# A change to a kernel

A Trainium2 kernel in Tile. Each change is traced through the code before it is run; then its result is given, and at the end why.

## The inputs

The reference program's inputs, by name, type and shape:

~~~text
x: float32 [16, 112, 256]
ctx_1024: float32 [16, 375, 256]
L0_xattn_Wq: float32 [256, 256]
L0_xattn_bq: float32 [256]
L0_xattn_Wk: float32 [256, 256]
L0_xattn_bk: float32 [256]
L0_xattn_Wv: float32 [256, 256]
L0_xattn_bv: float32 [256]
L0_ffn_w_router: float32 [256, 8]
L0_ffn_w_gating: float32 [256, 8]
L0_ffn_w_gate: float32 [8, 256, 1024]
L0_ffn_w_up: float32 [8, 256, 1024]
L0_ffn_w_down: float32 [8, 1024, 256]
~~~

## The kernel

This version passes the check below. Parts that the changes do not touch are left out, as marked.

~~~python
from contextlib import ExitStack
import concourse.bass as bass
import concourse.tile as tile
from concourse import mybir
from concourse.masks import make_identity
from concourse._compat import with_exitstack
F32 = mybir.dt.float32
FR = mybir.dt.float32r
AF = mybir.ActivationFunctionType
ALU = mybir.AluOpType
ET = mybir.EngineType
AX = mybir.AxisListType
PSUM = bass.MemoryType.PSUM
X_A11, X_A12, X_A22, X_S1, X_S2, X_S3, X_S4 = range(7)
# ... lines 15 to 24 left out
class Line:
# ... lines 26 to 30 left out
        self.uses = {}
# ... lines 32 to 34 left out
    def op(self, eng, cost, pri, emit, reads=(), writes=(), new=(), waits=(), kb=0, port=False):
        n = len(self.ops)
        if not isinstance(eng, tuple):
            eng, cost, go = (eng,), (cost,), emit
            emit = lambda e: go()
        deps = set()
        for k in reads:
            deps.update(self.writers[k])
        for k in waits:
            deps.update(self.uses[k])
        writes = tuple(writes) + tuple(x[1] for x in new)
        for k in tuple(reads) + writes:
            self.uses.setdefault(k, []).append(n)
        for k in writes:
            self.writers.setdefault(k, []).append(n)
        self.ops.append((eng, cost, pri, emit, deps, tuple(new), kb, port or eng == ("POOL",)))
        return n
    def run(self):
        ops = self.ops
        end, on, free = {}, {}, {}
        left = set(range(len(ops)))
        line = []
# ... lines 57 to 75 left out
        while left:
            ready = {}
            for n in left:
                engs, costs, pri, emit, deps, new, kb, port = ops[n]
# ... lines 80 to 107 left out
            kb, new, port = ops[n][6], ops[n][5], ops[n][7]
# ... lines 109 to 120 left out
        for at, n in sorted(line):
            ops[n][3](on[n])
        self.on = on
# ... lines 124 to 142 left out
):
    nc = tc.nc
    P = 128
    B, TQ, D = x.shape
    TK = cx.shape[1]
    E, _, FF = w_gate.shape
    KC = D // P
    NJ = FF // (2 * P)
    NT = B * TQ
    KT = 125
    NK = TK // KT
    G = 4
    GT = G * TQ
    NH = 2
    HT = NT // NH
    HB = B // NH
    N = HT // 2
    NTT = HT // P
    SCALE = 1.0 / 16.0
    EPS = 1e-5
    out_f = out.rearrange("b t d -> (b t) d")
    cpool = ctx.enter_context(tc.tile_pool(name="const", bufs=1))
    fpool = ctx.enter_context(tc.tile_pool(name="ffn", bufs=2))
    spool = ctx.enter_context(tc.tile_pool(name="small", bufs=3))
    pspool = ctx.enter_context(tc.tile_pool(name="ps", bufs=1, space=PSUM))
    ctx.enter_context(tc.manual_schedule(engines={ET.PE, ET.DVE, ET.Activation, ET.Pool}))
    V, GP = nc.vector, nc.gpsimd
    PASSES = ((0, 0), (0, 1), (1, 0))
    def f(t):
        return t.bitcast(F32)
    def psum(tag, name):
        return pspool.tile([P, 512], F32, tag=tag, name=name)
# ... lines 175 to 182 left out
    def buf(tag, shape, name, dtype=F32):
        if tag in AHEAD:
            fpool.tile([P, AHEAD.pop(tag)], F32, tag=f"ahead_{tag}", name=f"ahead_{tag}", bufs=1)
        return fpool.tile(shape, dtype, tag=tag, name=name, bufs=BUFS[tag])
# ... lines 187 to 193 left out
    warm = cpool.tile([P, G], F32, name="warm")
    ones = cpool.tile([1, P], F32, name="ones")
    nc.vector.memset(ones, 1.0)
    xs_hi = [[cpool.tile([P, N], FR, name=f"xs_hi{h}{i}") for i in range(7)] for h in range(NH)]
    xs_lo = [[cpool.tile([P, N], FR, name=f"xs_lo{h}{i}") for i in range(7)] for h in range(NH)]
    pairs = [(h, b, min(2, NTT - 2 * b)) for h in range(NH) for b in range((NTT + 1) // 2)]
    accs = {(h, b): cpool.tile([P, n, D], F32, name=f"acc{h}{b}") for h, b, n in pairs}
    acc = [accs[h, b][:, i, :] for h, b, n in pairs for i in range(n)]
    cw = cpool.tile([P, NT // P, E], F32, name="cw")
    r_sb = cpool.tile([P, KC], F32, name="r_sb")
# ... lines 204 to 245 stand in the diff
        nc.gpsimd.tensor_sub(xs_lo[h][i][:, c0:c1], block_x(h, i, c0, c1), f(xs_hi[h][i][:, c0:c1]))
    steps = [(e, h, j, m) for e in range(E) for h in range(NH) for j in range(NJ) for m in range(2)]
    PER = 2 * NJ
    NW = E * PER
    wts = {}
# ... lines 251 to 254 left out
    def load_raw(k):
        e, i = divmod(k, PER)
        j, m = divmod(i, 2)
        fs = slice(2 * j * P, (2 * j + 2) * P)
        raw = buf("raw", [P, 4, P], f"raw{k}")
# ... lines 260 to 264 left out
    def load_rawd(q):
        e, j = divmod(q, NJ)
        fs = slice(2 * j * P, (2 * j + 2) * P)
        rawds[q] = buf("rawd", [P, 2, D], f"rawd{q}")
        nc.sync.dma_start(rawds[q], w_down[e, fs, :].rearrange("(s p) d -> p s d", p=P))
    def load_t(k):
        b12, b11, b22, b21 = (raws[k][:, i, :] for i in range(4))
        tt = buf("tt", [P, 4, P], f"tt{k}")
        t1, t2, t3, t4 = (tt[:, i, :] for i in range(4))
        nc.gpsimd.tensor_sub(t1, b12, b11)
        nc.gpsimd.tensor_sub(t3, b22, b12)
        nc.gpsimd.tensor_sub(t2, b22, t1)
        nc.gpsimd.tensor_sub(t4, b21, t2)
# ... lines 278 to 289 stand in the diff
            nc.gpsimd.tensor_sub(wts[k][1][:, d], w, f(wts[k][0][:, d]))
    def load_d(q, *parts):
        for part in parts or (0, 1):
            if part == 0:
                t = buf("d", [P, 2, 2, D], f"wd{q}", FR)
                wds[q] = (t[:, 0], t[:, 1])
                nc.scalar.copy(t[:, 0], rawds[q])
            else:
                nc.gpsimd.tensor_sub(wds[q][1], rawds[q], f(wds[q][0]))
# ... lines 299 to 305 stand in the diff
            if i < EARLY:
                continue
            n = i - 2
            if i > EARLY:
                plan(n - 2, "raw", k)
        else:
            n = 2 * PER * (e - 1) + PER + (2, 4, 6, 7, 8, 10, 12, 13)[i]
# ... lines 313 to 331 stand in the diff
    def down_group():
        n, h, q, fi, t, hs, first, last = downs.pop(0)
        e = q // NJ
# ... lines 335 to 338 left out
        if opening:
            gather(t // 2)
            bk_[t // 2] = psum(f"D{t // 2}", f"pd{h}_{e}_{t // 2}")
        pd = bk_[t // 2][:, (t % 2) * D : (t % 2 + 1) * D]
# ... lines 343 to 350 left out
    def gather(bank, some=False):
# ... lines 352 to 366 left out
    def prod(n, ps, i, start, stop):
        e, h, j, m = steps[n]
        w_ = wts[e * PER + 2 * j + m]
        xi, wi = PROD[i]
        for s, (w, a) in enumerate(PASSES):
            nc.tensor.matmul(
                ps, w_[w][:, wi, :], (xs_hi, xs_lo)[a][h][xi],
                start=(start and s == 0), stop=(stop and s == 2), skip_group_check=True,
            )
    KEEP = 7
    def unwritten(d):
        n, _, _, fi, t = d[:5]
        halves = ((0,), (0, 1), (1,))[(t > 2) + (t > 3)]
        return n == newest[0] and any(f"hlo{T}{1 - fi}" in carry for T in halves)
    newest = [None]
    owed = [0]
    def fill(k, old_only=False):
        owed[0] += k
        while owed[0] and len(downs) > KEEP and not unwritten(downs[0]) and not (
            old_only and downs[0][0] == newest[0]
        ):
            down_group()
            owed[0] -= 1
        if len(downs) <= KEEP:
            owed[0] = 0
    sg = {}
    def tmp(tag, n):
        return buf(tag, [P, N], f"{tag}_{n}")
    def silu(n, blk, src, own=True):
        s = src if own else tmp("s", f"{n}s{blk[0]}")
        nc.scalar.activation(s, src, AF.Silu)
        sg[blk] = s
    carry = {}
    def finish(*names):
        for name in names:
            if name in carry:
                carry.pop(name)()
    def parts(hid, blk):
        T, F = blk
        return [t[:, T * N : (T + 1) * N] for t in hid[F]]
    def keep_hidden(hid, blk):
        hi, lo = parts(hid, blk)
        s = sg[blk]
        nc.scalar.copy(hi, s)
        carry["hlo%d%d" % blk] = lambda: nc.vector.tensor_sub(lo, s, f(hi))
    waiting = []
    def offer(n=1):
        while n and waiting:
            try:
                next(waiting[0])
                n -= 1
# ... lines 418 to 424 stand in the diff
            for k in hi_now:
                load_hi(k, part)
        hid = None
        if n % 2:
            hid = [
                (buf("hhi", [P, HT], f"hhi{n}_{F}", FR), buf("hlo", [P, HT], f"hlo{n}_{F}", FR)) for F in range(2)
            ]
        return hi, hid
    def leave(hid, blk):
        hi, lo = parts(hid, blk)
        s = sg[blk]
        carry["hhi%d%d" % blk] = lambda: nc.scalar.copy(hi, s)
# ... lines 437 to 479 stand in the diff
        hi, hid = begin(n)
        pa, pb, pc = (psum(t, f"p{t}{n}")[:, :N] for t in "ABC")
        if up:
            gather(2)
            gather(3)
        offer()
        prod(n, pa, 1, True, False)
        nc.scalar.copy(pb, pa)
        offer()
        prod(n, pc, 5, True, False)
        p5 = tmp("v1", f"{n}p5")
        nc.scalar.copy(p5, pc)
        finish("fourth")
# ... lines 493 to 509 stand in the diff
            hide((0, 0), pa)
            hi(1)
# ... lines 512 to 521 stand in the diff
        offer()
        prod(n, pe, 7, False, False)
        if up:
            keep_hidden(hid, (0, 0))
        else:
            silu(n, (0, 1), c12)
        c22 = tmp("s", f"{n}c22")
        nc.vector.tensor_add(c22, p5, pe)
        offer()
        if up:
            hide((0, 1), c12)
# ... lines 533 to 544 left out
        def fourth():
            prod(n, pe, 4, False, True)
            if up:
                hide((1, 0), pe)
                leave(hid, (1, 0))
            else:
                silu(n, (1, 0), pe, False)
        carry["fourth"] = fourth
    def queue_downs(n, hid):
        e, h, j, m = steps[n]
        order = [(0, t) for t in range(3)] + [(1, t) for t in range(NTT)] + [(0, t) for t in range(3, NTT)]
        if n == len(steps) - 1:
            order = [(F, t) for t in (0, 2, 4, 1, 3, 5, 6) for F in range(2)]
        seen = set()
        for F, t in order:
            last = j == NJ - 1 and t in seen
            seen.add(t)
# ... lines 562 to 568 stand in the diff
    banks_of = {}
    def copy_on(e, out, src):
        if e == "ACT":
            nc.scalar.copy(out, src)
        else:
            nc.vector.tensor_copy(out, src)
    EITHER = ("ACT", "DVE")
    def bank(key, shape):
        if key not in banks_of:
            name = "_".join(str(x) for x in key)
            banks_of[key] = psum(line.home[key], f"ps_{name}")
        return shaped(banks_of[key], shape)
    def own(bufs, key):
        return bufs[line.home[key] % len(bufs)]
    def many(name, *shape):
        return cpool.tile([P, *shape], F32, name=name)
    stx, mvx = many("stx", B, nc.vector.BN_STATS_DIM), many("mvx", B, nc.vector.BN_AGGR_DIM)
    st1, mv1 = many("st1", B, nc.vector.BN_STATS_DIM), many("mv1", B, nc.vector.BN_AGGR_DIM)
    rsx, nmx, rs1, nm1, cs = (many(n, B) for n in ("rsx", "nmx", "rs1", "nm1", "cs"))
    low, total = (many(n, B) for n in ("low", "total"))
    def load(pri, kb, emit, key, new=(), queue="SP"):
        op(queue, 0.45, pri, emit, writes=(key,), new=new, kb=kb)
    def row(queue, t, v):
        queue.dma_start(t[:1], v.rearrange("(o d) -> o d", o=1))
    def weight(queue, t, w):
        queue.dma_start(t, w.rearrange("(c p) d -> p c d", p=P))
# ... lines 595 to 613 stand in the diff
    def ctx_loaded(b):
        op("SP", 0.85, b - 3.5, lambda: load_ctx(b), new=(("ctx", ("ctx", b)),), kb=375)
    WARM = 7
    def idle():
        t = psum("A", "idle")
        for _ in range(WARM):
            nc.tensor.matmul(t, zero[:, :P], zero, start=True, stop=True)
    op("PE", 0.43 * WARM + 1.2, -50, idle)
    x_loaded(0)
    load(-19, 256, lambda: weight(nc.scalar, wn[:, 0], Wq), "wn0", queue="ACT")
    load(-18, 256, lambda: weight(nc.sync, wn[:, 1], Wk), "wn1")
    load(-17, 1, lambda: row(nc.scalar, b_b[:, 0], bq), "bq0", queue="ACT")
    load(-17, 1, lambda: row(nc.scalar, b_b[:, 1], bk), "bk0", queue="ACT")
    load(-17, 1, lambda: row(nc.scalar, bv_b, bv), "bv0", queue="ACT")
    op("ACT", 1.5, -16, lambda: nc.scalar.activation(warm, nhalf, AF.Exp), writes=("exp",))
    ctx_loaded(0)
    ctx_loaded(1)
    load(-1.9, 256, lambda: weight(nc.sync, wv, Wv), "wv")
# ... lines 632 to 638 stand in the diff
        op("PE", 0.45, pri, lambda: nc.tensor.matmul(bank(k, [P, D]), ones, t[:1], start=True, stop=True),
           reads=(name + "0",), new=(("bank", k),))
        op("ACT", 0.38, pri, lambda: nc.scalar.copy(t, bank(k, [P, D])), reads=(k,), writes=(name,))
    spread("bk", b_b[:, 1], -15)
    spread("bq", b_b[:, 0], -14)
    spread("bv", bv_b, -13)
    def turn_bias():
        for j in range(KC):
            nc.tensor.transpose(bank(("bkb",), [P, D])[:, j * P : (j + 1) * P], b_b[:, 1, j * P : (j + 1) * P], ident)
    op("PE", 0.22, -12, turn_bias, reads=("bk",), new=(("bank", ("bkb",)),))
    op("ACT", 0.38, -5, lambda: nc.scalar.copy(bkb.rearrange("p k q -> p (k q)"), bank(("bkb",), [P, D])),
       reads=(("bkb",),), writes=("bkb",))
# ... lines 651 to 694 left out
    op("PE", 0.87, -5, key_bias, reads=("bkb", ("wT", 0, 0), ("wT", 0, 1)), new=(("bank", ("vb",)),))
    op("DVE", 0.42, -5,
       lambda: nc.vector.tensor_scalar_mul(v_b, bank(("vb",), [P, D]), SCALE), reads=(("vb",),), writes=("v",))
    op("ACT", 0.63, 0, lambda: nc.scalar.copy(wv_hi, wv), reads=("wv",), writes=("wvh",))
    op("POOL", 1.27, 0, lambda: nc.gpsimd.tensor_sub(wv_lo, wv, f(wv_hi)), reads=("wv", "wvh"), writes=("wvb",))
    xn_t = {}
# ... lines 701 to 710 stand in the diff
            k = (g, part[0])
            for i in part:
                op("DVE", 0.62, pri, lambda i=i: stats(i), reads=("x0" if g + part[0] == 0 else ("xg", g),),
                   writes=(("st", *k),))
            op("DVE", 0.18, pri,
               lambda of=of: nc.vector.tensor_scalar_add(rsx[:TQ, of], mvx[:TQ, of, 1], EPS),
               reads=(("st", *k),), writes=(("va", *k),))
            op("POOL", 0.55 + 0.165 * (len(part) - 1), pri,
               lambda of=of, n=len(part): nc.gpsimd.tensor_tensor(
                   rsx[:TQ, of], rsx[:TQ, of], nhalf[:TQ, :n], op=ALU.pow),
               reads=(("va", *k),), writes=(("rs", *k),))
            op("DVE", 0.22, pri,
               lambda of=of: nc.vector.scalar_tensor_tensor(
                   nmx[:TQ, of], mvx[:TQ, of, 0], -1.0, rsx[:TQ, of], op0=ALU.mult, op1=ALU.mult),
               reads=(("rs", *k),), writes=[("nm", g, i) for i in part], port=True)
        def norm(i):
            if i % 2 == 0:
                xn_t[g, i // 2] = buf("tt", [TQ, 2, D], f"xn{g}_{i}")
# ... lines 729 to 740 stand in the diff
            key = ("xn", g, i // 2)
            by_dve = g == 0 and i % 2
            reads = [("nm", g, i), "x0" if g == 0 and i < 2 else ("xg", g)]
            if i % 2:
                reads.append(("xno", g, i // 2))
            elif i:
                reads.append(("xno", g, 0))
            elif g:
                reads.append(("xnd", g - 1))
            op("DVE" if by_dve else "ACT", 0.43 if by_dve else 0.55, pri, lambda i=i: norm(i), reads=reads,
               writes=((key,) if i % 2 else (("xno", g, i // 2),)) + (("xnd", g),),
# ... lines 752 to 758 stand in the diff
                nc.tensor.transpose(
                    bank(("xT", g, k), [P, GT])[:, i * TQ : (i + 1) * TQ],
                    xn_t[g, i // 2][:, i % 2, k * P : (k + 1) * P], ident[:TQ, :TQ],
                )
        for k in range(KC):
            op("PE", 0.4, pri, lambda k=k: turn(k), reads=(("xn", g, 0), ("xn", g, 1)),
               new=(("bank", ("xT", g, k)),))
            op(EITHER, (0.54, 0.6), pri, lambda e, k=k: copy_on(e, xnT_b[k], bank(("xT", g, k), [P, GT])),
               reads=(("xT", g, k),), new=((f"xnT{k}", ("xnT", g, k)),))
        def project(m):
            for k in range(KC):
                nc.tensor.matmul(
                    bank(("qk", g, m, 0), [P, GT]), m_sb[:, k, m * P : (m + 1) * P], xnT_b[k],
                    start=(k == 0), stop=(k == KC - 1),
                )
        for m in range(KC):
            op("PE", 1.51, pri, lambda m=m: project(m), reads=("m", ("xnT", g, 0), ("xnT", g, 1)),
               new=(("bank", ("qk", g, m, 0)),))
            op("ACT", 0.63, pri,
# ... lines 778 to 784 stand in the diff
                out=junk[:TQ], in0=xn_t[g, i // 2][:, i % 2, :], in1=v_b[:TQ], scale=1.0, scalar=0.0,
                op0=ALU.mult, op1=ALU.add, accum_out=cs[:TQ, b : b + 1],
            )
        for i in range(G):
            op("DVE", 0.52, pri + 0.5, lambda i=i: bias(i), reads=(("xn", g, i // 2), "v"), writes=(("c0", g),),
               port=True)
        op("DVE", 0.22, pri + 0.5,
           lambda: nc.vector.tensor_scalar(cs[:TQ, at], cs[:TQ, at], bqk_b[:TQ], None, op0=ALU.add),
           reads=(("c0", g), "bqk"), writes=(("c", g),))
    def batch(b):
        g, i = divmod(b, G)
        some = (BANKS[4:],) if b >= B - 2 else ()
        col = slice(b, b + 1)
        ct = lambda: own(ctx_b, ("ctx", b))
        ctT = lambda k: own(s_b[:6], ("ctT", b, k))[:, :TK]
        p = lambda: own(s_b[6:8], ("p", b))[:TQ, :TK]
        pT = lambda: own(s_b[8:], ("pT", b))[:KT, : NK * TQ].rearrange("p (c t) -> p c t", c=NK)
        aT = lambda: own(aT_b, ("aT", b))
        x1 = lambda: own(x1_b, ("x1", b))
# ... lines 804 to 851 left out
        op(EITHER, (0.36, 0.4), b, lambda e: copy_on(e, aT()[:, 0], bank(("aa", b), [P, KC, TQ])),
           reads=(("aa", b),), new=(("aT", ("aT", b)),))
        op("DVE", 0.41, b,
           lambda: nc.vector.tensor_sub(aT()[:, 1], bank(("aa", b), [P, KC, TQ]), f(aT()[:, 0])),
           reads=(("aa", b), ("aT", b)), writes=(("aTl", b),))
        def project():
            for k in range(KC):
                for s, (a, w) in enumerate(PASSES):
                    nc.tensor.matmul(
                        bank(("po", b), [TQ, D]), aT()[:, a, k, :], (wv_hi, wv_lo)[w][:, k, :],
                        start=(k == 0 and s == 0), stop=(k == KC - 1 and s == 2),
                    )
# ... lines 864 to 870 stand in the diff
            t0 = b * TQ
            while t0 < (b + 1) * TQ:
                tt, p0 = divmod(t0, P)
                n = min(P - p0, (b + 1) * TQ - t0)
                nc.sync.dma_start(acc[tt][p0 : p0 + n, :], x1()[t0 - b * TQ : t0 - b * TQ + n, :])
                t0 += n
        op("SP", 0.9, b - 10, keep, reads=(("x1", b),), kb=112)
        def stats():
            nc.vector.bn_stats(st1[:TQ, b, :], x1())
# ... lines 880 to 892 left out
        op("ACT", 0.2, b - 0.5,
           lambda: nc.scalar.activation(nm1[:TQ, col], nm1[:TQ, col], AF.Copy, scale=rs1[:TQ, col]),
           reads=(("rs1", b),), writes=(("nm1", b),))
        op("ACT", 0.55, b - 0.5, norm, reads=(("x1", b), ("nm1", b)), new=(("x1n", ("x1n", b)),))
# ... lines 897 to 900 left out
                )
        op("PE", 0.21, b, turn_x1, reads=(("x1n", b),), new=(("bank", ("xx", b), *some),))
        h, at = divmod(b, HB)
# ... lines 904 to 912 stand in the diff
    lmx = spool.tile([P, NTT, 2], F32, tag="lmx", name="lmx", bufs=1)
    lpr = spool.tile([P, NTT, E], F32, tag="lpr", name="lpr", bufs=1)
    lps = spool.tile([P, NTT], F32, tag="lps", name="lps", bufs=1)
    def route(h):
        key = ("lg", h)
        pri = (9.3, 21)[h]
        lg = lgs[h]
        def logits(j):
            for k in range(KC):
                nc.tensor.matmul(
                    bank(key, [P, NTT, 2 * E])[:, j, :], x1T[h][:, k, j * P : (j + 1) * P], wr[:, k, :],
                    start=(k == 0), stop=(k == KC - 1),
                )
        for j in range(NTT):
# ... lines 927 to 933 stand in the diff
        def shift():
            nc.vector.reduce_max(lmx, lg, axis=AX.X)
            nc.vector.tensor_sub(lg, lg, lmx.unsqueeze(3).to_broadcast([P, NTT, 2, E]))
        op("DVE", 0.9, pri, shift, reads=[("l", h)] + ([("cw", 0)] if h else []), writes=(("ls", h),))
# ... lines 938 to 944 stand in the diff
        def shares():
            nc.vector.tensor_mul(lg, lg, lmx.unsqueeze(3).to_broadcast([P, NTT, 2, E]))
            nc.vector.tensor_mul(lpr, lg[:, :, 0, :], lg[:, :, 1, :])
        def rest():
# ... lines 949 to 951 left out
        def weights():
            nc.vector.tensor_mul(
# ... lines 954 to 960 stand in the diff
        op("DVE", 0.6, pri + 12, rest, reads=(("w2", h),), writes=(("w3", h),))
        op("DVE", 0.3, pri + 12, weights, reads=(("w3", h),), writes=(("cw", h),))
    def split(h, i, pri, *reads):
        op("ACT", 0.57, pri, lambda: split_hi(h, i), reads=reads, writes=(("xh", h, i),))
        op("POOL", 1.12, pri, lambda: split_lo(h, i), reads=(("xh", h, i),) + reads, writes=(("xs", h, i),))
    early = lambda h: [("x1T", h * HB + b) for b in range(HB // 2)]
    late = lambda h: [("x1T", h * HB + b) for b in range(HB // 2, HB)]
    route(0)
    for h in range(NH):
        for i in (X_A11, X_A12):
            split(h, i, (6.5, 28)[h], *early(h))
    for n, i in enumerate((X_S1, X_S2, X_S3, X_S4)):
        op("DVE", 0.63, 9.5 + 0.1 * n, lambda i=i: sum_x(0, i),
           reads=early(0) + late(0) + [("sx", k) for k in (X_S1, X_S2, X_S3, X_S4)[:n]], writes=(("sx", i),),
           port=True)
# ... lines 976 to 994 stand in the diff
        pri = 11 + k
        op("SP", 0.45, pri - 3, lambda k=k: load_raw(k), new=(("raw", ("raw", k)),), kb=256)
        op("POOL", 1.9, pri, lambda k=k: load_t(k), reads=(("raw", k), ("xnd", B // G - 1)), new=(("tt", ("t", k)),))
        for part in range(2):
            op("ACT", (0.52, 0.63)[part], pri, lambda k=k, part=part: load_hi(k, part),
               reads=(("raw", k), ("t", k)) + ((("wh", k - 1 + part),) if k + part else ()), writes=(("wh", k),),
               waits=PLACES[k])
        for part in range(2):
            op("POOL", (1.02, 1.31)[part], pri, lambda k=k, part=part: load_lo(k, part),
               reads=(("wh", k), ("raw", k), ("t", k)), writes=(("w", k),))
    op("SP", 0.45, 11, lambda: load_raw(EARLY), new=(("raw", ("raw", EARLY)),), kb=256)
    op("POOL", 1.9, 29.5, lambda: load_t(EARLY), reads=(("raw", EARLY),), new=(("tt", ("t", EARLY)),))
    op("SP", 0.45, 9, lambda: load_rawd(0), writes=("rawd",), waits=("bq", "bk"), kb=256)
    op("ACT", 0.63, 13.5, lambda: load_d(0, 0), reads=("rawd",), writes=("d0h",), waits=("wn0", "wn1"))
    op("POOL", 1.3, 13.5, lambda: load_d(0, 1), reads=("rawd", "d0h"), writes=("d0",))
    e0 = {}
    def first(tag, i, start, stop):
# ... lines 1012 to 1014 left out
    def P1(tag, i, start, stop, reads=(), fresh=False):
        key = ("first", tag)
# ... lines 1017 to 1024 left out
    def add(out, u, v, *reads, waits=()):
        def go():
            if out not in e0:
                e0[out] = tmp("s", f"0{out}")
            nc.vector.tensor_add(e0[out], e0[u], e0[v])
        op("DVE", 0.63, 30, go, reads=reads, writes=((out, len(reads), v),), waits=waits)
        return (out, len(reads), v)
    P1("A", 1, True, False, fresh=True)
    op("ACT", 0.54, 30, v1_, reads=(("first", "A"),), writes=("v1",),
       waits=[("aT", B - 2), ("aTl", B - 2)])
    P1("B", 6, True, True, fresh=True)
# ... lines 1036 to 1044 stand in the diff
    P1("B", 4, True, True, reads=(w16,))
# ... lines 1046 to 1074 stand in the diff
            piece()
            yield
# ... lines 1077 to 1083 stand in the diff
    for _ in range(3):
        down_group()
    finish("fourth", "hhi11", "hhi10", "hlo00", "hlo01", "hlo11", "hlo10")
    while downs:
# ... lines 1088 to 1090 left out
    assert not todo, todo
# ... lines 1092 to 1097 left out
def kernel(**inputs):
# ... lines 1099 to 1105 left out
    for name in _INS:
        a = _np.ascontiguousarray(inputs[name])
        arrays[f"in_{name}_dram"] = a
        args.append(
            nc.dram_tensor(
# ... lines 1111 to 1113 left out
    for i, (shape, dtype) in enumerate(_OUTS):
        dt = _mybir.dt.from_np(_np.dtype(dtype))
        args.append(nc.dram_tensor(f"out_{i}_dram", shape, dt, kind="ExternalOutput").ap())
# ... lines 1117 to 1121 left out
~~~

## The check

Each version is built for the chip and then run in the instruction-level simulator with its race detector on. The run must end, and the outputs must be finite and agree with the reference within bounds. A version can fail by a data race, a semaphore race, a deadlock, NaN or inf, wrong values, a read of memory that it has not written, or a refusal by the build. The simulator fills memory that was never written with NaN and refuses most reads of bytes that still belong to an earlier tile. Tile gives a tile its slot at its first write; tiles of one tag take their slots in the order in which the code first writes them, while other ready work may be reordered; a deadlock over slots is found when the kernel is built. The race detector takes semaphore waits and drains, with what follows from them, as order. Queue order serves between TensorE's matmuls and transposes, except in the row-tile case below; on another engine it does not order a compute instruction's write after an earlier compute instruction's read, whatever the distance. It also counts as data races, when nothing orders them, two engines on one PSUM bank and 32-partition quadrant, reads included; two matmuls from different row tiles of one tiling mode into one bank and quadrant; and two Pool instructions in which different Q7 cores both read or both write the same 16 partitions, the cores being counted from each operand's start partition. A wait on an engine's compute instruction covers its earlier compute instructions. Most reads of SBUF or PSUM bytes last written under another tensor's name are refused, padding included.

## Change 1, to the kernel above

~~~diff
--- before.py
+++ after.py
@@ -204,42 +204,50 @@
     bqk_b = cpool.tile([P, 1], F32, name="bqk_b")
     wr = cpool.tile([P, KC, 2 * E], F32, name="wr")
     WF = 2 * 7 * P
-    wide = [buf("w", [P, WF], f"wide{i}") for i in range(7)]
+    wide = [buf("w", [P, WF], f"wide{i}") for i in range(8)]
     mixed = [wide[i] for i in (3, 0, 1)]
-    xg_b = [t[:TQ, : G * D].rearrange("t (b d) -> t b d", b=G) for t in mixed]
-    qk_b = [[wide[4][:, (2 * m + i) * GT : (2 * m + i + 1) * GT] for i in range(2)] for m in range(KC)]
-    xnT_b = [wide[5][:, k * GT : (k + 1) * GT] for k in range(KC)]
-    x1_b = [wide[5][:TQ, KC * GT + i * D : KC * GT + (i + 1) * D] for i in range(3)]
-    x1T = [wide[i].rearrange("p (k t) -> p k t", k=KC) for i in (2, 6)]
-    sx = buf("w", [P, 4, N], "sx")
-    ctx_b = [buf(("hhi", "hlo")[i % 2], [KT, NK, D], f"ctx{i}") for i in range(8)]
+    ctx_t = [buf(("hhi", "hlo")[i % 2], [P, HT], f"ctx{i}") for i in range(8)]
+    ctx_b = [t[:KT, : NK * D].rearrange("p (c d) -> p c d", c=NK) for t in ctx_t]
     ctx_b += [t[:KT, G * D : G * D + NK * D].rearrange("p (c d) -> p c d", c=NK) for t in mixed]
+    xg_b = [[t[:TQ, : G * D].rearrange("t (b d) -> t b d", b=G)] for t in mixed]
+    xg_b.append([t[:TQ, : 2 * D].rearrange("t (b d) -> t b d", b=2) for t in ctx_t[5:7]])
+    qk_b = [
+        [wide[4][:, (2 * m + i) * GT : (2 * m + i + 1) * GT] for i in range(2)]
+        + [ctx_t[7][:, m * GT : (m + 1) * GT]]
+        for m in range(KC)
+    ]
+    xnT_b = [wide[6][:, k * GT : (k + 1) * GT] for k in range(KC)]
+    x1_b = [wide[6][:TQ, KC * GT + i * D : KC * GT + (i + 1) * D] for i in range(3)]
+    x1T = [wide[i].rearrange("p (k t) -> p k t", k=KC) for i in (2, 7)]
     s_b = [buf("s", [P, N], f"s{i}") for i in range(11)]
     aT_b = [buf("v1", [P, 2, KC, TQ], f"aT{i}", FR) for i in range(2)]
     wn = buf("d", [P, 2, KC, D], "wn")
+    wv_b = buf("d", [P, 2, KC, D], "wv_b", FR)
     wT = buf("d", [P, 2, KC, D], "wT")
-    wv_b = buf("d", [P, 2, KC, D], "wv_b", FR)
     wv_hi, wv_lo = wv_b[:, 0], wv_b[:, 1]
     mix = buf("d", [P, 4, D], "mix")
     m_sb, bv_b, v_b = mix[:, :KC], mix[:, KC], mix[:, KC + 1]
     b_b = buf("rawd", [P, 2, D], "b_b")
     wv = buf("rawd", [P, KC, D], "wv")
+    sx = [[wide[5][:, k * N : (k + 1) * N] for k in range(4)]]
+    sx.append([t.rearrange(r)[:, k * N : (k + 1) * N] for t, r in (
+        (wT, "p s k d -> p (s k d)"), (mix, "p k d -> p (k d)")) for k in range(2)])
     junk = acc[-1]
     bkb = buf("y", [P, D], "bkb").rearrange("p (k q) -> p k q", k=KC)
     def blocks_of_x(h, c0, c1):
         return [x1T[h][:, k, s * N + c0 : s * N + c1] for s in range(2) for k in range(KC)]
-    def sum_x(h, i, c0=0, c1=N):
+    def sum_x(h, i, c0=0, c1=N, engine=V):
         a11, a12, a21, a22 = blocks_of_x(h, c0, c1)
-        s1, s2, s3, s4 = (sx[:, k, c0:c1] for k in range(4))
+        s1, s2, s3, s4 = (sx[h][k][:, c0:c1] for k in range(4))
         o, u, v, op = {
             X_S1: (s1, a21, a22, ALU.add), X_S2: (s2, s1, a11, ALU.subtract),
             X_S3: (s3, a11, a21, ALU.subtract), X_S4: (s4, a12, s2, ALU.subtract),
         }[i]
-        nc.vector.tensor_tensor(o, u, v, op=op)
+        engine.tensor_tensor(o, u, v, op=op)
     def block_x(h, i, c0, c1):
         a11, a12, a21, a22 = blocks_of_x(h, c0, c1)
         blocks = {X_A11: a11, X_A12: a12, X_A22: a22}
-        return blocks[i] if i in blocks else sx[:, i - X_S1, c0:c1]
+        return blocks[i] if i in blocks else sx[h][i - X_S1][:, c0:c1]
     def split_hi(h, i, c0=0, c1=N):
         nc.scalar.copy(xs_hi[h][i][:, c0:c1], block_x(h, i, c0, c1))
     def split_lo(h, i, c0=0, c1=N):
@@ -278,12 +286,15 @@
         tts[k] = tt
     def wparts(k):
         return ((slice(0, 3), raws[k][:, 1:4]), (slice(3, 7), tts[k]))
-    def load_hi(k, part):
+    def load_hi(k, part, copy=nc.scalar.copy):
         if k not in wts:
             t = buf("w", [P, 2, 7, P], f"w{k}", FR)
             wts[k] = (t[:, 0], t[:, 1])
         d, w = wparts(k)[part]
-        nc.scalar.copy(wts[k][0][:, d], w)
+        copy(wts[k][0][:, d], w)
+    def load_hi_slow(k):
+        for part in range(2):
+            load_hi(k, part, GP.tensor_copy)
     def load_lo(k, *parts):
         for part in parts or (0, 1):
             d, w = wparts(k)[part]
@@ -299,7 +310,7 @@
     todo = {}
     def plan(n, what, k):
         todo.setdefault((n, what), []).append(k)
-    EARLY = 3
+    EARLY = 6
     for k in range(NW):
         e, i = divmod(k, PER)
         if e == 0:
@@ -313,19 +324,21 @@
             plan(n - 2, "raw", k)
         if k > EARLY:
             plan(n - 1, "t", k)
-        plan(n, "hi", k)
+        if k == EARLY:
+            n = 1
+        plan(n, "hi" if k != EARLY else "ghi", k)
         plan(n + 1, "lo", k)
     for q in range(E * NJ):
         e, j = divmod(q, NJ)
         if q == 0:
             continue
-        n = 2 * j + 1 if e == 0 else 2 * PER * (e - 1) + PER + 2 * j + 7
+        n = 2 * j + 2 if e == 0 else 2 * PER * (e - 1) + PER + 2 * j + 7
         plan(n - 3, "rawd", q)
         plan(n, "d", q)
     def due(n, what, *more):
         for k in todo.pop((n, what), ()):
             {"raw": load_raw, "rawd": load_rawd, "t": load_t, "lo": load_lo, "d": load_d,
-             "hi": load_hi}[what](k, *more)
+             "hi": load_hi, "ghi": load_hi_slow}[what](k, *more)
     downs = []
     banks = {}
     done = {}
@@ -418,7 +431,7 @@
             except StopIteration:
                 waiting.pop(0)
     def begin(n):
-        for what in ("lo", "raw", "rawd", "t"):
+        for what in ("lo", "raw", "rawd", "t", "ghi"):
             due(n, what)
         hi_now = todo.pop((n, "hi"), ())
         def hi(part):
@@ -437,43 +450,105 @@
         carry["hlo%d%d" % blk] = lambda: nc.vector.tensor_sub(lo, s, f(hi))
     def hide(blk, src):
         nc.vector.tensor_mul(sg[blk], sg[blk], src)
-    def second_step():
-        n = 1
+    early_ = {}
+    def early_step(n, script):
         hi, hid = begin(n)
-        pb, pc, pe = (psum(t, f"p{t}{n}")[:, :N] for t in "BCE")
-        pa = e0["pa1"]
-        offer()
-        finish("silu01")
-        prod(n, pb, 6, True, True)
-        w16 = tmp("s", f"{n}w")
-        nc.vector.tensor_add(w16, e0["v11"], pb)
-        newest[0] = n
-        offer()
-        hi(0)
-        prod(n, pc, 5, True, False)
-        prod(n, pa, 2, False, True)
-        hi(1)
-        due(n, "d")
-        prod(n, pe, 7, True, True)
-        u3 = tmp("s", f"{n}u")
-        nc.vector.tensor_add(u3, w16, pe)
-        c22 = tmp("s", f"{n}c22")
-        nc.vector.tensor_add(c22, u3, pc)
-        prod(n, pb, 4, True, True)
-        nc.vector.tensor_add(u3, u3, pb)
-        hide((0, 0), pa)
-        offer(2)
-        keep_hidden(hid, (0, 0))
-        prod(n, pc, 3, False, True)
-        nc.vector.tensor_add(w16, w16, pc)
-        hide((1, 1), c22)
-        leave(hid, (1, 1))
-        offer(2)
-        hide((1, 0), u3)
-        leave(hid, (1, 0))
-        hide((0, 1), w16)
-        leave(hid, (0, 1))
-        queue_downs(n, hid)
+        st = early_[n] = {"hid": hid}
+        if n == 1:
+            st.update(pa=e0["pa1"], pb=e0["pb1"])
+        def ps(name):
+            if name not in st:
+                tag = "D3" if name == "pa" and n == 2 else name[1].upper()
+                st[name] = psum(tag, f"p{name[1].upper()}{n}")[:, :N]
+            return st[name]
+        def new(name, tag):
+            st[name] = tmp(tag, f"{n}{name}")
+            return st[name]
+        def gated(k, blk):
+            if k == 0:
+                return e0[{(0, 0): "A", (0, 1): "c12", (1, 0): "c21", (1, 1): "c22"}[blk]]
+            return early_[k][{(0, 0): "pa", (0, 1): "c12", (1, 0): "pe", (1, 1): "c22"}[blk]]
+        for word in script.split():
+            what, _, of = word.partition(":")
+            if of:
+                k, blk = int(of[0]), tuple(int(x) for x in of[1:])
+            if what == "P1":
+                prod(n, ps("pa"), 1, True, False)
+            elif what == "P2":
+                prod(n, ps("pa"), 2, False, True)
+            elif what == "P3":
+                prod(n, ps("pc"), 3, False, True)
+                nc.vector.tensor_add(new("c12", "s"), st["w16"], ps("pc"))
+            elif what == "P4":
+                prod(k, early_[k]["pe"], 4, False, True)
+            elif what == "P5":
+                prod(n, ps("pc"), 5, True, False)
+            elif what == "P6":
+                prod(n, ps("pb"), 6, False, True)
+            elif what == "P7":
+                prod(n, ps("pe"), 7, False, False)
+                nc.vector.tensor_add(new("c22", "s"), st["p5"], ps("pe"))
+            elif what == "toB":
+                nc.scalar.copy(ps("pb"), ps("pa"))
+            elif what == "p5":
+                nc.scalar.copy(new("p5", "v1"), ps("pc"))
+            elif what == "q5":
+                nc.vector.tensor_copy(new("p5", "v1"), ps("pc"))
+            elif what == "toE":
+                nc.scalar.copy(ps("pe"), ps("pb"))
+            elif what == "w16":
+                nc.vector.tensor_copy(new("w16", "v1"), ps("pb"))
+            elif what == "silu":
+                silu(k, blk, gated(k, blk), blk in ((0, 1), (1, 1)) or k == 0 and blk == (1, 0))
+                early_[k, blk] = sg[blk]
+            elif what == "hide":
+                nc.vector.tensor_mul(early_[k - 1, blk], early_[k - 1, blk], gated(k, blk))
+            elif what == "hhi":
+                nc.scalar.copy(parts(early_[k]["hid"], blk)[0], early_[k - 1, blk])
+            elif what in ("hlo", "glo"):
+                hi_, lo_ = parts(early_[k]["hid"], blk)
+                (V if what == "hlo" else GP).tensor_sub(lo_, early_[k - 1, blk], f(hi_))
+            elif what == "exps":
+                tail[0]()
+            elif what in ("hi0", "hi1"):
+                hi(int(what[2]))
+            elif what == "d":
+                due(n, "d")
+            elif what == "offer":
+                offer()
+            elif what == "downs":
+                newest[0] += n % 2 * (n - newest[0])
+                fill(7, n % 2 == 0)
+            else:
+                assert what == "queue", what
+                newest[0] = n
+                queue_downs(n, hid)
+    def left_over(n, names):
+        for name in names:
+            what, blk = name[:3], (int(name[3]), int(name[4]))
+            hi, lo = parts(early_[n]["hid"], blk)
+            s = early_[n - 1, blk]
+            if what == "hhi":
+                carry[name] = lambda hi=hi, s=s: nc.scalar.copy(hi, s)
+            else:
+                carry[name] = lambda hi=hi, lo=lo, s=s: nc.vector.tensor_sub(lo, s, f(hi))
+        def fourth():
+            prod(n, early_[n]["pe"], 4, False, True)
+            s = early_[n - 1, (1, 0)]
+            nc.vector.tensor_mul(s, s, early_[n]["pe"])
+        carry["fourth"] = fourth
+    LEFT = ("hhi01", "hhi11", "hhi10", "hlo00", "hlo01", "hlo11", "hlo10")
+    SCRIPTS = {
+        1: """P2 P6 toE w16 P5 p5 exps silu:000 P7 P3 hide:100 queue""",
+        2: """P1 toB silu:010 P5 p5 P4:1 hide:110 P6 toE w16 silu:001 silu:011 P2 P3 P7 hhi:100 hide:101 hlo:100
+              hide:111""",
+        3: """P1 toB P5 p5 silu:200 P4:2 silu:210 P6 toE w16 hhi:101 hhi:111 hlo:101 silu:201 P2 hide:300 P3
+              hlo:111 silu:211 P7 offer hide:301 hhi:110 glo:110 offer offer downs hhi:300 offer queue""",
+        4: """P1 toB P5 p5 P4:3 hide:310 P6 toE w16 hide:311 hhi:301 hlo:300 P2 silu:400 d P3
+              hhi:311 silu:401 hi0 P7 hlo:301 offer downs silu:411 hi1 hlo:311 offer""",
+        5: """P1 toB P5 p5 P4:4 silu:410 P6 toE w16 hhi:310 offer offer P2 offer P3
+              hlo:310 hide:500 P7 hide:501 hi0 hhi:500 offer hi1 downs hide:511 offer queue""",
+    }
     def step(n):
         e, h, j, m = steps[n]
         up = m == 1
@@ -493,17 +568,15 @@
         if up:
             newest[0] = n
         else:
-            if n > 2:
-                finish("hhi11", "hlo00", "hlo01")
+            finish("hhi00", "hhi01", "hhi11", "hlo00", "hlo01")
             gather(0)
         prod(n, pb, 6, False, True)
         pe = psum("E", f"pE{n}")[:, :N]
         nc.scalar.copy(pe, pb)
         w16 = tmp("v1", f"{n}w")
         nc.vector.tensor_copy(w16, pb)
-        if n > 2:
-            finish("hhi10")
-            hi(0)
+        finish("hhi10")
+        hi(0)
         offer()
         prod(n, pa, 2, False, True)
         if up:
@@ -512,10 +585,8 @@
             due(n, "d")
         else:
             silu(n, (0, 0), pa, False)
-            if n == 2:
-                hi(0)
-                finish("hhi01", "hhi11", "hhi10")
             hi(1)
+            due(n, "d")
         prod(n, pc, 3, False, True)
         c12 = tmp("s", f"{n}c12")
         nc.vector.tensor_add(c12, w16, pc)
@@ -562,7 +633,7 @@
             downs.append((n, h, e * NJ + j, 1 - F, t, hid[F], j == 0, last))
     BANKS = ("A", "B", "C", "E", "D0", "D1", "D2", "D3")
     line = Line({
-        "bank": BANKS, "xg": 3, "ctx": 11, "xnT0": 1, "xnT1": 1, "qk0": 2, "qk1": 2, "ctT": 6, "p": 2,
+        "bank": BANKS, "xg": 4, "ctx": 11, "xnT0": 1, "xnT1": 1, "qk0": (0, 1, 2), "qk1": (0, 1, 2), "ctT": 6, "p": 2,
         "pT": 3, "aT": 2, "x1": 3, "x1n": 2, "tt": 2, "raw": 3,
     })
     op = line.op
@@ -595,19 +666,28 @@
     def load_router():
         nc.sync.dma_start(wr[:, :, :E], w_router.rearrange("(c p) e -> p c e", p=P))
         nc.sync.dma_start(wr[:, :, E:], w_gating.rearrange("(c p) e -> p c e", p=P))
+    def x_at(g, i):
+        parts = own(xg_b, ("xg", g))
+        n = G // len(parts)
+        return parts[i // n][:, i % n, :]
     def load_x(g):
-        nc.sync.dma_start(own(xg_b, ("xg", g)), x[g * G : (g + 1) * G].rearrange("b t d -> t b d"))
+        b = g * G
+        for t in own(xg_b, ("xg", g)):
+            n = t.shape[1]
+            nc.sync.dma_start(t, x[b : b + n].rearrange("b t d -> t b d"))
+            b += n
     def load_ctx(b):
         t = own(ctx_b, ("ctx", b))
         src = cx[b].rearrange("(p c) d -> p c d", c=NK)
         nc.sync.dma_start(t[:TQ], src[:TQ])
         nc.sync.dma_start(t[TQ:], src[TQ:])
     def load_x0(i):
-        t = own(xg_b, ("xg", 0))
+        t = own(xg_b, ("xg", 0))[0]
         nc.sync.dma_start(t[:, i : i + 2, :], x[i : i + 2].rearrange("b t d -> t b d"))
     def x_loaded(g):
         if g:
-            op("SP", 0.45, 4 * g - 6, lambda: load_x(g), new=(("xg", ("xg", g)),), kb=448)
+            op("SP", 0.45 if g < 3 else 0.9, 4 * g - 6, lambda: load_x(g), new=(("xg", ("xg", g)),),
+               waits=(("ctx", 5), ("ctx", 6)) if g == 3 else (), kb=448)
             return
         op("SP", 0.45, -22, lambda: load_x0(0), writes=("x0",), new=(("xg", ("xg", 0)),), kb=224)
         op("SP", 0.45, -22, lambda: load_x0(2), writes=(("xg", 0),), kb=224)
@@ -632,7 +712,7 @@
     load(1.0, 16, load_router, "wr")
     for b in range(2, B):
         ctx_loaded(b)
-    for g in range(1, B // G):
+    for g in range(1, B // G - 1):
         x_loaded(g)
     def spread(name, t, pri):
         k = ("b", name)
@@ -701,10 +781,10 @@
     def group(g):
         pri = 4 * g - 2.5 if g else -6
         at = slice(g * G, (g + 1) * G)
-        xt = lambda: own(xg_b, ("xg", g))
+        xt = lambda i: x_at(g, i)
         def stats(i):
             b = g * G + i
-            nc.vector.bn_stats(stx[:TQ, b, :], xt()[:, i, :])
+            nc.vector.bn_stats(stx[:TQ, b, :], xt(i))
             nc.vector.bn_aggr(mvx[:TQ, b, :], stx[:TQ, b, :])
         for part in ((0, 1), (2, 3)) if g == 0 else (range(G),):
             of = slice(g * G + part[0], g * G + part[-1] + 1)
@@ -729,12 +809,12 @@
             b = g * G + i
             if g == 0 and i % 2:
                 nc.vector.tensor_scalar(
-                    xn_t[g, i // 2][:, i % 2, :], xt()[:, i, :], mvx[:TQ, b, 0:1], rsx[:TQ, b : b + 1],
+                    xn_t[g, i // 2][:, i % 2, :], xt(i), mvx[:TQ, b, 0:1], rsx[:TQ, b : b + 1],
                     op0=ALU.subtract, op1=ALU.mult,
                 )
             else:
                 nc.scalar.activation(
-                    xn_t[g, i // 2][:, i % 2, :], xt()[:, i, :], AF.Identity,
+                    xn_t[g, i // 2][:, i % 2, :], xt(i), AF.Identity,
                     bias=nmx[:TQ, b : b + 1], scale=rsx[:TQ, b : b + 1],
                 )
         for i in range(G):
@@ -752,7 +832,7 @@
                new=(() if i % 2 else (("tt", key),)), port=by_dve)
         for i in range(G):
             op("POOL", 0.83, pri + 2,
-               lambda i=i: nc.gpsimd.tensor_add(xt()[:, i, :], xt()[:, i, :], bv_b[:TQ]),
+               lambda i=i: nc.gpsimd.tensor_add(xt(i), xt(i), bv_b[:TQ]),
                reads=(("xn", g, 0), ("xn", g, 1), ("xg", g), "bv"), writes=(("xb", g, i),))
         def turn(k):
             for i in range(G):
@@ -778,7 +858,8 @@
                lambda m=m: nc.scalar.activation(
                    own(qk_b[m], ("qk", g, m)), bank(("qk", g, m, 0), [P, GT]), AF.Identity,
                    bias=r_sb[:, m : m + 1]),
-               reads=(("qk", g, m, 0), "r"), new=((f"qk{m}", ("qk", g, m)),))
+               reads=(("qk", g, m, 0), "r"), new=((f"qk{m}", ("qk", g, m), (0, 1, 0, 2)[g]),),
+               waits=(("ctx", 7),) if g == 3 else ())
         def bias(i):
             b = g * G + i
             nc.vector.tensor_tensor_reduce(
@@ -864,7 +945,7 @@
         op("PE", 0.75, b, project, reads=(("aT", b), ("aTl", b), "wvb"), new=(("bank", ("po", b), *some),))
         op("DVE", 0.5, b,
            lambda: nc.vector.scalar_tensor_tensor(
-               x1(), bank(("po", b), [TQ, D]), total[:TQ, col], own(xg_b, ("xg", g))[:, i, :],
+               x1(), bank(("po", b), [TQ, D]), total[:TQ, col], x_at(g, i),
                op0=ALU.mult, op1=ALU.add),
            reads=(("po", b), ("rl", b), ("xb", g, i), ("xg", g)), new=(("x1", ("x1", b)),))
         def keep():
@@ -904,9 +985,12 @@
         op(EITHER, (0.36, 0.4), b,
            lambda e: copy_on(e, x1T[h][:, :, at * TQ : (at + 1) * TQ], bank(("xx", b), [P, KC, TQ])),
            reads=(("xx", b),), writes=(("x1T", b),))
-    for g in range(B // G):
+    for g in range(B // G - 1):
         group(g)
     for b in range(B):
+        if b == B - G:
+            x_loaded(B // G - 1)
+            group(B // G - 1)
         batch(b)
     tail = []
     lgs = [spool.tile([P, NTT, 2, E], F32, tag=f"lg{h}", name=f"lg{h}", bufs=1) for h in range(NH)]
@@ -927,7 +1011,7 @@
             b0, b1 = j * P // TQ, (j * P + P - 1) // TQ
             op("PE", 0.46, pri, lambda j=j: logits(j),
                reads=["wr"] + [("x1T", h * HB + b) for b in range(b0, b1 + 1)] + ([key] if j else []),
-               writes=((key,) if j else ()), new=(() if j else (("bank", key, *((BANKS[4:],) if h else ())),)))
+               writes=((key,) if j else ()), new=(() if j else (("bank", key, *((("D0", "D1", "D3"),) if h else ())),)))
         op("ACT", 0.26, pri,
            lambda: nc.scalar.copy(lg, bank(key, [P, NTT, 2 * E]).rearrange("p j (s e) -> p j s e", s=2)),
            reads=(key,), writes=(("l", h),))
@@ -938,7 +1022,8 @@
         def exps():
             nc.scalar.activation(lg[:, :, 0, :], lg[:, :, 0, :], AF.Exp)
             nc.scalar.activation(lg[:, :, 1, :], lg[:, :, 1, :], AF.Exp, scale=10.0)
-        op("ACT", 0.5, pri, exps, reads=(("ls", h),), writes=(("le", h), "exp"))
+        if not h:
+            op("ACT", 0.5, pri, exps, reads=(("ls", h),), writes=(("le", h), "exp"))
         def sums():
             nc.vector.reduce_sum(lmx, lg, axis=AX.X)
             nc.vector.reciprocal(lmx, lmx)
@@ -954,7 +1039,7 @@
                 cw[:, h * NTT : (h + 1) * NTT, :], lpr, lps.unsqueeze(2).to_broadcast([P, NTT, E])
             )
         if h:
-            tail.extend((sums, shares, rest, weights))
+            tail.extend((exps, sums, shares, rest, weights))
             return
         op("DVE", 0.5, pri + 12, sums, reads=(("le", h),), writes=(("w1", h),))
         op("DVE", 0.55, pri + 12, shares, reads=(("w1", h),), writes=(("w2", h),))
@@ -976,19 +1061,10 @@
     for i in (X_S2, X_S1, X_S3, X_A22, X_S4):
         split(0, i, 10.5, *late(0), *([("sx", i)] if i != X_A22 else []))
     route(1)
-    M = N // 2
-    there = [("x1T", HB + b) for b in (0, 1, HB // 2, HB // 2 + 1)]
-    SUMS = (X_S1, X_S2, X_S3, X_S4)
-    for n, i in enumerate(SUMS):
-        op("DVE", 0.36, 29 + 0.1 * n, lambda i=i: sum_x(1, i, 0, M),
-           reads=there + [("sx1", k) for k in SUMS[:n]] + [("xs", 0, k) for k in SUMS], writes=(("sx1", i),),
-           port=True)
-    for i in (X_A22, X_S1, X_S2, X_S3, X_S4):
-        of = there + ([("sx1", i)] if i != X_A22 else [])
-        op("ACT", 0.37, 29, lambda i=i: split_hi(1, i, 0, M), reads=of, writes=(("xh1", i),))
-        op("POOL", 0.62, 29, lambda i=i: split_lo(1, i, 0, M), reads=[("xh1", i)] + of, writes=(("xs1", i),))
     PLACES = {
         0: [("xg", 1), ("ctx", 9)], 1: [("xg", 2), ("ctx", 10)], 2: [("x1T", b) for b in range(HB)],
+        3: [("xg", 0), ("ctx", 8)], 4: [("qk", g, m) for g in range(3) for m in range(KC)],
+        5: [("sx", i) for i in (X_S1, X_S2, X_S3, X_S4)],
     }
     raw_of = {}
     for k in range(EARLY):
@@ -1036,9 +1112,6 @@
     w16 = add("w", "v1", "B", "v1", ("first", "B"), waits=tail_s)
     P1("C", 5, True, False, fresh=True)
     P1("A", 2, False, True, reads=("v1",))
-    def silu0():
-        silu(0, (0, 0), e0["A"], False)
-    op("ACT", 1.9, 30, silu0, reads=(("first", "A"), "exp", w16), writes=("silu0",))
     P1("E", 7, True, True, fresh=True)
     u3 = add("u", "w", "E", w16, ("first", "E"))
     c22 = add("c22", "u", "C", u3, ("first", "C"))
@@ -1046,29 +1119,29 @@
     c21 = add("c21", "u", "B", u3, ("first", "B"), c22)
     P1("C", 3, False, True, reads=(c22,))
     c12 = add("c12", "w", "C", u3, c21, ("first", "C"), c22)
-    op("ACT", 0.58, 30, lambda: silu(0, (1, 1), e0["c22"]), reads=(c22, c21, "silu0"), writes=("silu11",))
-    op("ACT", 0.58, 30, lambda: silu(0, (1, 0), e0["c21"]), reads=(c21, "silu11"), writes=("silu10",))
     def second():
         e0["pa1"] = bank(("second",), [P, N])
         prod(1, e0["pa1"], 1, True, False)
-    def v1_second():
-        e0["v11"] = tmp("v1", 1)
-        nc.scalar.copy(e0["v11"], e0["pa1"])
-    op("PE", 0.61, 31, second, reads=(("w", 1), ("xs", 0, X_A11)), new=(("bank", ("second",), BANKS[4:]),))
-    line.uses["second",].append(None)
-    op("ACT", 0.54, 31, v1_second, reads=(("second",), "v1"), writes=("v11",), waits=[("aT", B - 1), ("aTl", B - 1)])
+    def seed():
+        e0["pb1"] = bank(("pb1",), [P, N])
+        nc.scalar.copy(e0["pb1"], e0["pa1"])
+    op("PE", 0.61, 31, second, reads=(("w", 1), ("xs", 0, X_A11)), new=(("bank", ("second",), "D2"),))
+    op("ACT", 0.54, 31, seed, reads=(("second",),), new=(("bank", ("pb1",), "B"),))
+    for key in (("second",), ("pb1",), ("first", "A")):
+        line.uses[key].append(None)
     line.run()
-    carry["silu01"] = lambda: silu(0, (0, 1), e0["c12"])
     for what in ("raw", "rawd"):
         due(0, what)
     def later(what, *blocks):
-        return lambda: [what(1, i, M, N) for i in blocks]
+        return lambda: [what(1, i) for i in blocks]
+    def slow(i):
+        return lambda: sum_x(1, i, engine=GP)
     REST = {
-        3: [later(sum_x, X_S1, X_S2), later(split_hi, X_A22), later(split_lo, X_A22), later(sum_x, X_S3),
-            later(split_hi, X_S1, X_S2), later(sum_x, X_S4)],
-        4: [later(split_lo, X_S1), later(split_hi, X_S3), later(split_lo, X_S2), later(split_hi, X_S4),
-            later(split_lo, X_S3), later(split_lo, X_S4)],
-        7: tail[:1], 8: tail[1:2], 9: tail[2:3], 10: tail[3:],
+        3: [slow(X_S1), slow(X_S2), later(split_hi, X_A22), later(split_lo, X_A22)],
+        4: [slow(X_S3), slow(X_S4)],
+        5: [later(split_hi, X_S1), later(split_lo, X_S1), later(split_hi, X_S2), later(split_lo, X_S2)],
+        6: [later(split_hi, X_S3), later(split_lo, X_S3)],
+        7: [later(split_hi, X_S4), later(split_lo, X_S4)] + tail[1:2], 8: tail[2:3], 9: tail[3:4], 10: tail[4:],
     }
     def parts_of(pieces):
         for piece in pieces:
@@ -1077,7 +1150,12 @@
     for n in range(1, len(steps)):
         if n in REST:
             waiting.append(parts_of(REST[n]))
-        step(n) if n > 1 else second_step()
+        if n in SCRIPTS:
+            early_step(n, SCRIPTS[n])
+        else:
+            step(n)
+        if n == max(SCRIPTS):
+            left_over(n, LEFT)
         offer()
         assert not waiting
     KEEP = 0
~~~

### Trace

1. Hunks in order.
 - Buffers: `wide` grows to 8 tiles of tag "w" and the separate `sx` tile goes. `ctx_t` becomes `[P, HT]`, with `xg_b[3]` in `ctx_t[5:7]` and a third `qk_b` in `ctx_t[7]`. `wv_b` is listed before `wT`. `sx[0]` is in `wide[5]`, `sx[1]` in `wT` and `mix`.
 - `sum_x` takes an engine; `load_hi` takes a copy, with `load_hi_slow` on Pool.
 - `EARLY = 6`, "ghi" plans, and `load_d` one step later for e = 0.
 - `second_step` becomes `early_step` with scripts for steps 1 to 5, plus `left_over`.
 - `step` loses its `n > 2` cases, and `due(n,"d")` is added to the even branch.
 - Line: xg 4, qk homes given, group 3 created late, route(1) banks D0/D1/D3.
 - Softmax `exps` of half 1 moves to the tail; half-sums of half 1 leave the line; PLACES 3 to 5 are added.
 - `second` is fixed to D2 and a `seed` copy goes into B; REST is rewritten.

2. Sizes. `GT = 4*TQ`, and load sizes of 448 and 375 kb fit TQ = 112, TK = 375, D = 256. Then B = 16 (homes `(0,1,0,2)[g]` give four groups), NT = 1792, HT = 896, N = 448, NTT = 7, NK = 3. The table of eight offsets gives PER = 8, NJ = 4. ctx needs 768 of 896; xg3 needs 512 of 896 in each of two tiles; qk in `ctx_t[7]` needs 2*448 = 896, exact. `sx[0]` needs 1792 = WF. `sx[1]` needs 896 of 1024 in each of `wT` and `mix`. `wide[6]` holds 896 + 768 = 1664 of 1792. The "w" count is 7 + 1 before and 8 now. Space does not move.

3. Does xg3 overwrite live ctx data? `waits=(("ctx", 5), ("ctx", 6))` reads `self.uses` at creation, and `if b == B - G: x_loaded(...)` creates it after batches 0 to 11, so the readers are recorded. The qk copy likewise has `waits=(("ctx", 7),)`. Contexts 11 to 15 with 11 homes fall on 0 to 4 in rotation; the home picker is left out. The views belong to the same tiles, so names agree. `x_at(3, i)` gives `parts[i//2][:, i%2]`, matching the two DMAs.

4. Line restrictions: `(("bank", ("second",), "D2"))` is a string and the qk home an int. The code that reads them is left out, so nothing is concluded.

5. Slots of "w". w0 to w5 wait on PLACES: wide0 (xg1, ctx9), wide1 (xg2, ctx10), wide2 (x1T half 0), wide3 (xg0, ctx8), wide4 (qk of groups 0 to 2), wide5 (sx). All uses are recorded before the loop, since splits and batches stand earlier in the code. w6 is written by "ghi" in `begin(1)`, after the line, where xnT and x1 have no further reader. w7: n = 5, so raw in step 3, t in 4, hi in 5, lo in 6, use in 7. wide7 is x1T[1], last read by `slow(X_S4)` in step 4. Script 4 has two offers for two pieces, and the loop's `offer()` retires the generator. No write precedes a later reader.

6. k = 6: raw and t are in the line, "ghi" at 1, "lo" at 2, used at step 6. `if i > EARLY` keeps raw from being planned twice. Pool `tensor_copy` writes an FR tile from SBUF; no PSUM is involved.

7. Slots of "d". wd0 follows wn. wd1 is loaded in script 4 (`d`), when `wv_b` is dead while `wT` and `mix` carry sx[1]. wd2 is loaded in step 6: S1 and S2 in `wT` are last read by `split_lo` in step 5 (four pieces, five offers). wd3 is loaded in step 8: S3 and S4 in `mix` finish in steps 6 and 7. A freed tile exists for each, and the order wn, wv_b, wT, mix also fits. If slots rotated in first-write order instead, `mix` (its `bv_b` row is an early DMA) would be asked for at step 4; the printed lines do not show such a rule.

8. Does a down read `wds[q]` before it exists? q = 1 is queued at the end of script 3; step 3 pops 7 of n = 1, step 4 pops the other 7 under `old_only`, after `d`. Step 5 pops 7 of n = 3. q = 2 is queued in step 5; in step 6 no `fill` appears before `due(n, "d")`. Good.

9. Hidden blocks against downs. n = 1: 100 in step 2; 101, 111 and `hhi:110 glo:110` in step 3 before `downs`. n = 3: hhi 300 in step 3, the rest in step 4, 310 in step 5 before `downs`. n = 5: hhi 500 in step 5, seven names in `LEFT`, all emitted by carry names `unwritten` knows, with `fourth` finished before `hhi10`. hhi5_0's first write follows the last down of n = 1. Closed by emission order.

10. Tag "s", 11 slots, in order: w, u, c22, c21, c12, s000, c22_1, c12_1, c12_2, c22_2, s200, then s210, c12_3, c22_3, s400, c12_4, c22_4. w and u are free by then. c22_0's last reader `hlo:111` is emitted before P7 of step 3. c21_0 is freed by `glo:110`, c12_0 by `hlo:101`, s000 by `hlo:100`. Before step 5's three, c22_1, c12_1 and c12_2 are freed too, the last by `hlo:301` in step 4. Before step 6's, c22_2, s200 and s210 are freed by `hlo:311`, `hlo:300`, `hlo:310`. No cycle. Tag "v1" alternates p5 and w16, each read within its step.

11. PSUM. Step 1's P6 now has start False onto an ACT-written seed in B. The Trainium skill's PSUM page says such a matmul adds only where the written bit is set, and engine writes leave bits alone. B was last written by product 4 over N columns, start True, so bits stand. E was written by product 7 over N columns, then seeded by `toE`. Batches B-2 and B-1 (their context transposes apart) and route(1) are kept off A, B, C, E. Bank A, read by `silu:000`, is held by the appended None.

12. D banks: pa1 in D2 is read by `hide:100` in step 1; pa2 in D3 is read by `silu:200` in step 3. Downs of step 3 have t 0 to 3, so D0 and D1; D2 and D3 open in step 4.

13. Algebra: c22 = p5 + (p1+p6+p7), c12 = (p1+p6) + (p5+p3), pe gains p4 through `P4:k` before `hide` or `silu` of (1,0), and before the next `toE`. Every block of steps 0 to 5 gets its silu and one hide (510 in `fourth`).

14. Half 1: A22 in step 3, S1/S2 in 5, S3 in 6, S4 in 7, all before step 8. Tail: exps in script 1, sums in 7, shares 8, rest 9, weights 10, as late as before for weights. Script 3 has four offers for four pieces. Pool chains S1 to S2 on matching partitions, so each core reads its own.

15. Nothing failed. The riskiest access is P6 accumulating on the seed in B, closed by the N-wide product 4 written there first; next is the slot choice in "d", closed by `wv_b` being dead at step 4. What remains is the left-out line scheduler. The forecast is a pass.

Verdict before the run: it passes the check (chance of passing: 70 in 100).

### Result

The version passed the check. It also gave the right result on a Trainium2 chip.

## Why change 1 passed

A near version deadlocked:

~~~text
DeadlockException: Deadlock detected!
Tile rawd3_1757 (needed by I-1758, InstDMACopy from kernel.py::277) is waiting for a slot of tag 'rawd' of pool 'ffn' (bufs=2); all of that tag's slots are held by rawd1_1504, rawd2_1586.
Tile raw9_2125 (needed by I-2126, InstDMACopy from kernel.py::268) is waiting for a slot of tag 'raw' of pool 'ffn' (bufs=3); all of that tag's slots are held by raw6_1294, raw7_1584, raw8_1976.
Tile pE2_1561 (needed by I-1562, InstTensorCopy from kernel.py::491) is waiting for a slot of tag 'E' of pool 'ps' (bufs=1); all of that tag's slots are held by pE1_1516.
[cut]
~~~

From that version to this one (the hunks that bear on the fault; 11 others are left out):

~~~diff
--- before.py
+++ after.py
@@ -488,4 +493,6 @@
             elif what == "p5":
                 nc.scalar.copy(new("p5", "v1"), ps("pc"))
+            elif what == "q5":
+                nc.vector.tensor_copy(new("p5", "v1"), ps("pc"))
             elif what == "toE":
                 nc.scalar.copy(ps("pe"), ps("pb"))
@@ -531,10 +538,15 @@
             nc.vector.tensor_mul(s, s, early_[n]["pe"])
         carry["fourth"] = fourth
-    LEFT = ("hhi11", "hhi10", "hlo00", "hlo01", "hlo11", "hlo10", "hhi00", "hhi01")
+    LEFT = ("hhi01", "hhi11", "hhi10", "hlo00", "hlo01", "hlo11", "hlo10")
     SCRIPTS = {
-        1: """P2 P6 toE w16 P5 p5 exps silu:000 P7 P3 silu:011 hide:100 hide:111 queue""",
-        2: """P1 toB P5 p5 P4:1 P6 toE w16 hhi:100 silu:001 silu:010 P2 P3 hide:101 P7 hide:110 hlo:100 offer""",
-        3: """P1 toB P5 p5 silu:200 P4:2 silu:211 P6 toE w16 hhi:101 silu:201 P2 hide:300 hlo:101
-              hhi:111 P3 hlo:111 P7 silu:210 hide:301 hide:311 d offer downs hhi:110 offer queue hlo:110""",
+        1: """P2 P6 toE w16 P5 p5 exps silu:000 P7 P3 hide:100 queue""",
+        2: """P1 toB silu:010 P5 p5 P4:1 hide:110 P6 toE w16 silu:001 silu:011 P2 P3 P7 hhi:100 hide:101 hlo:100
+              hide:111""",
+        3: """P1 toB P5 p5 silu:200 P4:2 silu:210 P6 toE w16 hhi:101 hhi:111 hlo:101 silu:201 P2 hide:300 P3
+              hlo:111 silu:211 P7 offer hide:301 hhi:110 glo:110 offer offer downs hhi:300 offer queue""",
+        4: """P1 toB P5 p5 P4:3 hide:310 P6 toE w16 hide:311 hhi:301 hlo:300 P2 silu:400 d P3
+              hhi:311 silu:401 hi0 P7 hlo:301 offer downs silu:411 hi1 hlo:311 offer""",
+        5: """P1 toB P5 p5 P4:4 silu:410 P6 toE w16 hhi:310 offer offer P2 offer P3
+              hlo:310 hide:500 P7 hide:501 hi0 hhi:500 offer hi1 downs hide:511 offer queue""",
     }
     def step(n):
~~~

The place most likely to break is PSUM tag "E", which has one slot. The near version's message says `pE2` waits while `pE1` holds it. The instruction it names, `kernel.py::491`, falls on `nc.scalar.copy(ps("pe"), ps("pb"))`, the `toE` word, when counted from the near version's hunk.

There script 2 ran `P4:1 P6 toE` and only later `silu:010` and `hide:110`. `hide:110` is the last reader of `pE1`. It multiplies onto the result of `silu:010`, and that silu stood behind `toE` on the Scalar engine. `manual_schedule` lists that engine, so its instructions presumably keep code order. Thus `toE` waits for `hide:110`, which waits for `silu:010`, which waits for `toE`. `hide:110` also stood, on the Vector engine, behind the add of `P7`, which reads `pE2`; that closes the ring a second way.

The present script, `P1 toB silu:010 P5 p5 P4:1 hide:110 P6 toE`, puts both before `toE`. Later steps do the same: `P4:2 silu:210 P6 toE`, `P4:3 hide:310 P6 toE`, `P4:4 silu:410 P6 toE`. At step 6, `finish("fourth")` precedes the new `pE`.

The `raw` and `rawd` waits are likely consequences, since the engines that free those tiles stop too.

The deciding rule, a tile needs a slot at its first write, comes from the stated check and the message.

The trace in hindsight. The forecast was right, but the trace only brushed the main risk. Step 13 places `P4:k` "before the next `toE`"; it never asks whether the last reader of `pE`, `hide` or `silu` of block (1,0), also precedes `toE` on queues that can reach it. Step 10's cycle search covers tag "s" alone.

Recounted and holding: the sizes in step 2, the offers in steps 5, 7 and 14, the downs in steps 8 and 12, the count of eleven slots in step 10. At least two details are false, though neither changes a conclusion. In step 9, `unwritten` looks only for `hlo` names, so the three `hhi` names in `LEFT` rest on the order of the `finish` calls. In step 10, "v1" does not strictly alternate, since script 1 writes `w16` before `p5` and script 2 writes `p5` first.

Step 3's rotation of contexts over homes is a guess, and steps 4 and 15 rest on the left-out scheduler. The pass shows that it accepts these homes and banks, and that the "d" order in step 7 causes no deadlock.

To carry over. When a hand-ordered script reuses a one-slot PSUM tag, find the last reader of the old tile and everything that reader needs, and check that none of it is queued behind the new tile's first write on that write's engine, or behind a reader of the new tile on another engine.
